# Moving a nineteenth table from gathers to the one-hot lookup, and repacking the SBUF scratch to make room

A Trainium2 kernel in raw Bass, reviewed for correctness before it was run.

## The reference

~~~python
import numpy as np
import jax
import jax.numpy as jnp
def _softmax(x, axis=-1):
    return jax.nn.softmax(x, axis=axis)
def _gelu(x):
    return jax.nn.gelu(x, approximate=True)
def _silu(x):
    return jax.nn.silu(x)
def _sigmoid(x):
    return jax.nn.sigmoid(x)
def _layernorm(x, axis=-1, eps=1e-05):
    m = jnp.mean(x, axis=axis, keepdims=True)
    v = jnp.var(x, axis=axis, keepdims=True)
    return (x - m) / jnp.sqrt(v + eps)
def _scatter_add(tgt, idx, src, axis=0):
    return tgt.at[idx].add(src)
def _segment_sum(src, seg, n):
    return jax.ops.segment_sum(src, seg, n)
kernel_name = 'mk_dlrm_tower_d1_rec_r8_5a7e67'
def setup_inputs(seed: int=0):
    np.random.seed(seed)
    _w = jnp.asarray
    def _rec_inputs():
        import jax
        import jax.numpy as jnp
        _tk = jax.random.key(seed)
        dense_ctx = jax.random.normal(jax.random.fold_in(_tk, 190), (2048, 16), jnp.float32)
        ids = jnp.stack([jax.random.randint(jax.random.fold_in(_tk, 200 + f), (2048,), 0, v, jnp.int32) for f, v in enumerate([1000, 12500, 125000, 1000, 1000, 1000, 1000, 1000, 1250, 125000, 1250, 1250, 12500, 125000, 1250, 125000, 125000, 1000, 1000, 12500, 1250, 1250, 1000, 1250, 12500, 12500, 1000, 1250, 12500, 12500, 125000, 1000])], axis=1)
        tbl_0 = 0.05 * jax.random.normal(jax.random.fold_in(_tk, 500 + 0), (1000, 16), jnp.float32)
        tbl_1 = 0.05 * jax.random.normal(jax.random.fold_in(_tk, 500 + 1), (12500, 16), jnp.float32)
        tbl_2 = 0.05 * jax.random.normal(jax.random.fold_in(_tk, 500 + 2), (125000, 16), jnp.float32)
        tbl_3 = 0.05 * jax.random.normal(jax.random.fold_in(_tk, 500 + 3), (1000, 16), jnp.float32)
        tbl_4 = 0.05 * jax.random.normal(jax.random.fold_in(_tk, 500 + 4), (1000, 16), jnp.float32)
        tbl_5 = 0.05 * jax.random.normal(jax.random.fold_in(_tk, 500 + 5), (1000, 16), jnp.float32)
        tbl_6 = 0.05 * jax.random.normal(jax.random.fold_in(_tk, 500 + 6), (1000, 16), jnp.float32)
        tbl_7 = 0.05 * jax.random.normal(jax.random.fold_in(_tk, 500 + 7), (1000, 16), jnp.float32)
        tbl_8 = 0.05 * jax.random.normal(jax.random.fold_in(_tk, 500 + 8), (1250, 16), jnp.float32)
        tbl_9 = 0.05 * jax.random.normal(jax.random.fold_in(_tk, 500 + 9), (125000, 16), jnp.float32)
        tbl_10 = 0.05 * jax.random.normal(jax.random.fold_in(_tk, 500 + 10), (1250, 16), jnp.float32)
        tbl_11 = 0.05 * jax.random.normal(jax.random.fold_in(_tk, 500 + 11), (1250, 16), jnp.float32)
        tbl_12 = 0.05 * jax.random.normal(jax.random.fold_in(_tk, 500 + 12), (12500, 16), jnp.float32)
        tbl_13 = 0.05 * jax.random.normal(jax.random.fold_in(_tk, 500 + 13), (125000, 16), jnp.float32)
        tbl_14 = 0.05 * jax.random.normal(jax.random.fold_in(_tk, 500 + 14), (1250, 16), jnp.float32)
        tbl_15 = 0.05 * jax.random.normal(jax.random.fold_in(_tk, 500 + 15), (125000, 16), jnp.float32)
        tbl_16 = 0.05 * jax.random.normal(jax.random.fold_in(_tk, 500 + 16), (125000, 16), jnp.float32)
        tbl_17 = 0.05 * jax.random.normal(jax.random.fold_in(_tk, 500 + 17), (1000, 16), jnp.float32)
        tbl_18 = 0.05 * jax.random.normal(jax.random.fold_in(_tk, 500 + 18), (1000, 16), jnp.float32)
        tbl_19 = 0.05 * jax.random.normal(jax.random.fold_in(_tk, 500 + 19), (12500, 16), jnp.float32)
        tbl_20 = 0.05 * jax.random.normal(jax.random.fold_in(_tk, 500 + 20), (1250, 16), jnp.float32)
        tbl_21 = 0.05 * jax.random.normal(jax.random.fold_in(_tk, 500 + 21), (1250, 16), jnp.float32)
        tbl_22 = 0.05 * jax.random.normal(jax.random.fold_in(_tk, 500 + 22), (1000, 16), jnp.float32)
        tbl_23 = 0.05 * jax.random.normal(jax.random.fold_in(_tk, 500 + 23), (1250, 16), jnp.float32)
        tbl_24 = 0.05 * jax.random.normal(jax.random.fold_in(_tk, 500 + 24), (12500, 16), jnp.float32)
        tbl_25 = 0.05 * jax.random.normal(jax.random.fold_in(_tk, 500 + 25), (12500, 16), jnp.float32)
        tbl_26 = 0.05 * jax.random.normal(jax.random.fold_in(_tk, 500 + 26), (1000, 16), jnp.float32)
        tbl_27 = 0.05 * jax.random.normal(jax.random.fold_in(_tk, 500 + 27), (1250, 16), jnp.float32)
        tbl_28 = 0.05 * jax.random.normal(jax.random.fold_in(_tk, 500 + 28), (12500, 16), jnp.float32)
        tbl_29 = 0.05 * jax.random.normal(jax.random.fold_in(_tk, 500 + 29), (12500, 16), jnp.float32)
        tbl_30 = 0.05 * jax.random.normal(jax.random.fold_in(_tk, 500 + 30), (125000, 16), jnp.float32)
        tbl_31 = 0.05 * jax.random.normal(jax.random.fold_in(_tk, 500 + 31), (1000, 16), jnp.float32)
        _rk = jax.random.fold_in(_tk, 7)
        W_top1 = 0.0441942 * jax.random.normal(jax.random.fold_in(_tk, 801), (512, 512), jnp.float32)
        W_top2 = 0.0441942 * jax.random.normal(jax.random.fold_in(_tk, 802), (512, 256), jnp.float32)
        W_top3 = 0.0625 * jax.random.normal(jax.random.fold_in(_tk, 803), (256, 1), jnp.float32)
        b_top1 = jnp.zeros((512,), jnp.float32)
        b_top2 = jnp.zeros((256,), jnp.float32)
        return (dense_ctx, ids, tbl_0, tbl_1, tbl_2, tbl_3, tbl_4, tbl_5, tbl_6, tbl_7, tbl_8, tbl_9, tbl_10, tbl_11, tbl_12, tbl_13, tbl_14, tbl_15, tbl_16, tbl_17, tbl_18, tbl_19, tbl_20, tbl_21, tbl_22, tbl_23, tbl_24, tbl_25, tbl_26, tbl_27, tbl_28, tbl_29, tbl_30, tbl_31, W_top1, b_top1, W_top2, b_top2, W_top3)
    dense_ctx, ids, tbl_0, tbl_1, tbl_2, tbl_3, tbl_4, tbl_5, tbl_6, tbl_7, tbl_8, tbl_9, tbl_10, tbl_11, tbl_12, tbl_13, tbl_14, tbl_15, tbl_16, tbl_17, tbl_18, tbl_19, tbl_20, tbl_21, tbl_22, tbl_23, tbl_24, tbl_25, tbl_26, tbl_27, tbl_28, tbl_29, tbl_30, tbl_31, W_top1, b_top1, W_top2, b_top2, W_top3 = _rec_inputs()
    def _L0_rec_setup():
        import jax, jax.numpy as jnp
        import numpy as np
        def _pair_indices(num_fields: int):
            row, col = ([], [])
            for i in range(num_fields - 1):
                for j in range(i + 1, num_fields):
                    row.append(i)
                    col.append(j)
            return (np.asarray(row, dtype=np.int32), np.asarray(col, dtype=np.int32))
        key = jax.random.key(seed)
        B, F, D = (2048, 32, 16)
        x = jax.random.normal(key, (B, F, D), dtype=jnp.float32)
        return {'x': x}
    _L0_rec_all = _L0_rec_setup()
    _L0_rec_in = {k: v for k, v in _L0_rec_all.items() if k in ()}
    del _L0_rec_all
    return {'dense_ctx': dense_ctx, 'ids': ids, 'tbl_0': tbl_0, 'tbl_1': tbl_1, 'tbl_2': tbl_2, 'tbl_3': tbl_3, 'tbl_4': tbl_4, 'tbl_5': tbl_5, 'tbl_6': tbl_6, 'tbl_7': tbl_7, 'tbl_8': tbl_8, 'tbl_9': tbl_9, 'tbl_10': tbl_10, 'tbl_11': tbl_11, 'tbl_12': tbl_12, 'tbl_13': tbl_13, 'tbl_14': tbl_14, 'tbl_15': tbl_15, 'tbl_16': tbl_16, 'tbl_17': tbl_17, 'tbl_18': tbl_18, 'tbl_19': tbl_19, 'tbl_20': tbl_20, 'tbl_21': tbl_21, 'tbl_22': tbl_22, 'tbl_23': tbl_23, 'tbl_24': tbl_24, 'tbl_25': tbl_25, 'tbl_26': tbl_26, 'tbl_27': tbl_27, 'tbl_28': tbl_28, 'tbl_29': tbl_29, 'tbl_30': tbl_30, 'tbl_31': tbl_31, 'W_top1': W_top1, 'b_top1': b_top1, 'W_top2': W_top2, 'b_top2': b_top2, 'W_top3': W_top3}
def reference(dense_ctx, ids, tbl_0, tbl_1, tbl_2, tbl_3, tbl_4, tbl_5, tbl_6, tbl_7, tbl_8, tbl_9, tbl_10, tbl_11, tbl_12, tbl_13, tbl_14, tbl_15, tbl_16, tbl_17, tbl_18, tbl_19, tbl_20, tbl_21, tbl_22, tbl_23, tbl_24, tbl_25, tbl_26, tbl_27, tbl_28, tbl_29, tbl_30, tbl_31, W_top1, b_top1, W_top2, b_top2, W_top3):
    import jax
    import jax.numpy as jnp
    def _L0_rec_ref(x):
        import jax, jax.numpy as jnp
        import numpy as np
        def _pair_indices(num_fields: int):
            row, col = ([], [])
            for i in range(num_fields - 1):
                for j in range(i + 1, num_fields):
                    row.append(i)
                    col.append(j)
            return (np.asarray(row, dtype=np.int32), np.asarray(col, dtype=np.int32))
        num_fields = x.shape[1]
        row, col = _pair_indices(num_fields)
        return jnp.sum(x[:, row, :] * x[:, col, :], axis=2)
    e = jnp.stack([tbl_0[ids[:, 0]], tbl_1[ids[:, 1]], tbl_2[ids[:, 2]], tbl_3[ids[:, 3]], tbl_4[ids[:, 4]], tbl_5[ids[:, 5]], tbl_6[ids[:, 6]], tbl_7[ids[:, 7]], tbl_8[ids[:, 8]], tbl_9[ids[:, 9]], tbl_10[ids[:, 10]], tbl_11[ids[:, 11]], tbl_12[ids[:, 12]], tbl_13[ids[:, 13]], tbl_14[ids[:, 14]], tbl_15[ids[:, 15]], tbl_16[ids[:, 16]], tbl_17[ids[:, 17]], tbl_18[ids[:, 18]], tbl_19[ids[:, 19]], tbl_20[ids[:, 20]], tbl_21[ids[:, 21]], tbl_22[ids[:, 22]], tbl_23[ids[:, 23]], tbl_24[ids[:, 24]], tbl_25[ids[:, 25]], tbl_26[ids[:, 26]], tbl_27[ids[:, 27]], tbl_28[ids[:, 28]], tbl_29[ids[:, 29]], tbl_30[ids[:, 30]], tbl_31[ids[:, 31]]], axis=1)
    z = _L0_rec_ref(e)
    z = z.reshape(z.shape[0], -1)
    h = jnp.concatenate([z, dense_ctx], axis=1)
    h = jnp.maximum(h @ W_top1 + b_top1, 0.0)
    h = jnp.maximum(h @ W_top2 + b_top2, 0.0)
    y = h @ W_top3
    return y
_drawn_inputs = setup_inputs
def setup_inputs(seed=0):
    import zlib
    import numpy as np
    out = dict(_drawn_inputs(seed))
    spreads = {'b_top1': (0.0, 0.1), 'b_top2': (0.0, 0.1)}
    factors = {'tbl_0': 4.938,
     'tbl_1': 4.823,
     'tbl_2': 4.627,
     'tbl_3': 4.486,
     'tbl_4': 3.969,
     'tbl_5': 5.084,
     'tbl_6': 4.379,
     'tbl_7': 4.032,
     'tbl_8': 4.652,
     'tbl_9': 4.4,
     'tbl_10': 4.424,
     'tbl_11': 4.3,
     'tbl_12': 4.211,
     'tbl_13': 4.053,
     'tbl_14': 4.747,
     'tbl_15': 4.431,
     'tbl_16': 4.121,
     'tbl_17': 4.773,
     'tbl_18': 4.191,
     'tbl_19': 4.4,
     'tbl_20': 4.221,
     'tbl_21': 4.446,
     'tbl_22': 4.568,
     'tbl_23': 4.702,
     'tbl_24': 4.664,
     'tbl_25': 4.218,
     'tbl_26': 4.504,
     'tbl_27': 4.493,
     'tbl_28': 4.703,
     'tbl_29': 4.443,
     'tbl_30': 4.5,
     'tbl_31': 4.818}
    for name, (base, spread) in spreads.items():
        noise = np.random.default_rng([zlib.crc32(name.encode()), seed]).standard_normal(out[name].shape)
        drawn = base * np.exp(spread * noise) if base else spread * noise
        out[name] = jnp.asarray(drawn.astype(out[name].dtype))
    for name, factor in factors.items():
        out[name] = (out[name] * factor).astype(out[name].dtype)
    return out
~~~

## The kernel before

This version passed the check below.

~~~python
P = 128
SPAN = 256
MOST_ROWS = 1280
MOST_SMALL = 18
def field_order(sizes):
    small = sorted((f for f, v in enumerate(sizes) if v <= MOST_ROWS), key=lambda f: (-(-sizes[f] // SPAN), f))
    small = small[:MOST_SMALL]
    return small, [f for f in range(len(sizes)) if f not in small]
def shifted_pairs(fields):
    return [(i, (i + k) % fields) for k in range(1, fields // 2 + 1)
            for i in range(fields if 2 * k < fields else fields // 2)]
def build(nc, dense, ids_flat, ids_small, ids_large, large, tbl, widths, w1, b1, w2, b2, w3, consts, out):
    import concourse.bass as bass
    from concourse import mybir
    from contextlib import ExitStack
    fp32, fp32r, bf16, i32 = mybir.dt.float32, mybir.dt.float32r, mybir.dt.bfloat16, mybir.dt.int32
    ALU, ACT = mybir.AluOpType, mybir.ActivationFunctionType
    B, L = ids_large.shape
    S = len(widths)
    F = S + L
    D = large[0].shape[1]
    DENSE = dense.shape[1]
    H1, H2 = w2.shape
    TILES = B // P
    GT = 4
    GROUPS = TILES // GT
    GB = GT * P
    HB = 2 * P
    HALVES = B // HB
    AHEAD = GT - 1
    KEEP_AHEAD = AHEAD - 1
    NPAIR = F * (F - 1) // 2
    KT1, KT2, KT3 = (NPAIR + DENSE) // P, H1 // P, H2 // P
    WRAP = F // 2
    ROW = F * D
    SHIFTS = P // F
    CAND = sum(widths)
    HIGHS = max(widths) // D
    FEW = min(widths) // D
    N_FEW = sum(w == FEW * D for w in widths)
    COLS_FEW = N_FEW * FEW * D
    OFF = [sum(widths[:f]) for f in range(S)]
    ctx = ExitStack()
    with ctx:
        def sb(name, shape, dt=fp32):
            return ctx.enter_context(nc.sbuf_tensor(name, shape, dt))
        def pb(name, shape):
            return ctx.enter_context(nc.psum_tensor(name, shape, fp32))
        def sem(name):
            return ctx.enter_context(nc.semaphore(name))
        w1_sb = sb("w1_sb", [P, 2, KT1 * H1], fp32r)
        w2_sb = sb("w2_sb", [P, 2, KT2 * H2], fp32r)
        feat = sb("feat", [P, 2, 2, KT1, GB], fp32r)
        h1 = sb("h1", [P, 2, KT2, GB], fp32r)
        h1_whole = [sb(f"h1_whole{s}", [P, GB]) for s in range(2)]
        w3_sb = sb("w3_sb", [P, KT3])
        b1_sb = sb("b1_sb", [P, KT2])
        b2_sb = sb("b2_sb", [P, KT3])
        consts_sb = sb("consts_sb", [P, consts.shape[1]])
        ident = consts_sb[:, 0:P]
        low_no = consts_sb[:, P:P + 2]
        high_no = consts_sb[:, P + 2:P + 2 + HIGHS]
        idx = [sb(f"idx{s}", [P, L], i32) for s in range(GT)]
        emb = [sb(f"emb{s}", [P, (F + WRAP) * D]) for s in range(GT)]
        prod = sb("prod", [P, KT1, P * D])
        h2 = sb("h2", [P, KT3, GB])
        y_all = sb("y_all", [1, B])
        dense_all = sb("dense_all", [P, TILES, DENSE])
        ids_f = sb("ids_f", [P, S * B // P], i32)
        low_b = sb("low_b", [P, S * B // P], bf16)
        ids_s = sb("ids_s", [P, TILES, S], i32)
        mask = sb("mask", [P, TILES * S, HIGHS])
        masked = sb("masked", [P, CAND])
        low_all = sb("low_all", [P, S * HB], bf16)
        onehot = [sb(f"onehot{s}", [P, 2, S * HB], bf16) for s in range(2)]
        parts = sb("parts", [P, 3, 2 * CAND], bf16)
        prod_flat = prod[:, :, :].rearrange("p k c -> p (k c)")
        tbl_sb = prod_flat[:, 0:2 * CAND]
        rest = prod_flat[:, 2 * CAND:4 * CAND]
        w1_whole = prod_flat[:, 4 * CAND:4 * CAND + KT1 * H1]
        w2_whole = prod_flat[:, 4 * CAND + KT1 * H1:4 * CAND + KT1 * H1 + KT2 * H2]
        low_dram = nc.dram_tensor("low_dram", (S * B,), bf16).ap()
        cand = pb("cand", [P, 3 * 512])
        pairsT = [pb(f"pairsT{s}", [P, KT1, P]) for s in range(2)]
        dense_ps = [pb(f"dense_ps{s}", [P, GB]) for s in range(2)]
        y_ps = pb("y_ps", [P, GB])
        prep_in = sem("prep_in")
        tbl_in = sem("tbl_in")
        weights_in = sem("weights_in")
        small_in = sem("small_in")
        dense_in = sem("dense_in")
        idx_in = [sem(f"idx_in{s}") for s in range(GT)]
        gathered = [sem(f"gathered{s}") for s in range(GT)]
        low_int = sem("low_int")
        low_ready = sem("low_ready")
        low_stored = sem("low_stored")
        low_in = sem("low_in")
        high_ready = sem("high_ready")
        part_ready = [sem(f"part_ready{k}") for k in range(2)]
        rest_ready = [sem(f"rest_ready{k}") for k in range(2)]
        onehot_ready = sem("onehot_ready")
        cand_ready = sem("cand_ready")
        mask_ready = sem("mask_ready")
        cand_used = sem("cand_used")
        kept = sem("kept")
        wrapped = sem("wrapped")
        multiplied = sem("multiplied")
        prod_used = sem("prod_used")
        tiles_started = sem("tiles_started")
        weight_part = sem("weight_part")
        dense_placed = sem("dense_placed")
        feat_first = sem("feat_first")
        feat_out = sem("feat_out")
        h1_first = sem("h1_first")
        h1_whole_out = sem("h1_whole_out")
        h1_out = sem("h1_out")
        dense_done = sem("dense_done")
        dense_out = sem("dense_out")
        y_done = sem("y_done")
        y_out = sem("y_out")
        stored = [sem(f"stored{s}") for s in range(2)]
        ND = KT2 + KT3
        block = ctx.enter_context(nc.Block())
        @block.sync
        def _(sp):
            idx_t = ids_large.rearrange("(t p) f -> t p f", p=P)
            sp.dma_start(idx[0][:, :], idx_t[0, :, :]).then_inc(idx_in[0], 16)
            sp.dma_start(ids_f[:, :], ids_flat).then_inc(prep_in, 16)
            for t in range(1, GT):
                sp.dma_start(idx[t][:, :], idx_t[t, :, :]).then_inc(idx_in[t], 16)
            sp.wait_ge(low_ready, 1)
            sp.dma_start(low_dram.rearrange("(p c) -> p c", p=P), low_b[:, :]).then_inc(low_stored, 16)
            sp.wait_ge(low_stored, 16)
            def load_low(h):
                row = low_dram[h * S * HB:(h + 1) * S * HB]
                sp.dma_start(low_all[:, :], row.partition_broadcast(P)).then_inc(low_in, 16)
            load_low(0)
            sp.dma_start(consts_sb[:, :], consts).then_inc(prep_in, 16)
            sp.dma_start(ids_s[:, :, :], ids_small.rearrange("(t p) f -> p t f", p=P)).then_inc(prep_in, 16)
            sp.dma_start(dense_all[:, :, :], dense.rearrange("(t p) f -> p t f", p=P)).then_inc(dense_in, 16)
            sp.dma_start(w1_whole.rearrange("p (k n) -> p k n", k=KT1),
                         w1.rearrange("(k p) n -> p k n", p=P)).then_inc(weights_in, 16)
            sp.dma_start(w2_whole.rearrange("p (k n) -> p k n", k=KT2),
                         w2.rearrange("(k p) n -> p k n", p=P)).then_inc(weights_in, 16)
            sp.dma_start(w3_sb[:, :], w3).then_inc(small_in, 16)
            sp.dma_start(b1_sb[:, :], b1).then_inc(small_in, 16)
            sp.dma_start(b2_sb[:, :], b2).then_inc(small_in, 16)
            for h in range(1, HALVES):
                sp.wait_ge(onehot_ready, 2 * h)
                load_low(h)
                for t in (2 * h, 2 * h + 1):
                    if t >= GT:
                        sp.wait_ge(gathered[t % GT], t // GT * 16 * L)
                        sp.dma_start(idx[t % GT][:, :], idx_t[t, :, :]).then_inc(idx_in[t % GT], 16)
            out_g = out.rearrange("(g b) o -> g o b", g=GROUPS)
            for g in range(GROUPS):
                sp.wait_ge(y_out, g + 1)
                sp.dma_start(out_g[g, :, :], y_all[0:1, g * GB:(g + 1) * GB]).then_inc(stored[g % 2], 16)
            for s in range(2):
                sp.wait_ge(stored[s], GROUPS // 2 * 16)
        @block.gpsimd
        def _(pool):
            def gather(g, q):
                pool.wait_ge(multiplied, g * (GT * KT1) + KT1 * (q + 1))
                pool.wait_ge(idx_in[q], g * 16 + 16)
                pool.sem_inc(tiles_started, 1)
                for f in range(L):
                    nc.gpsimd.indirect_dma_start(
                        out=emb[q][:, (S + f) * D:(S + f + 1) * D], out_offset=None, in_=large[f],
                        in_offset=bass.IndirectOffsetOnAxis(ap=idx[q][:, f:f + 1], axis=0),
                    ).then_inc(gathered[q], 16)
            gather(0, 0)
            pool.wait_ge(weight_part, 2)
            for w, whole in ((w1_sb, w1_whole), (w2_sb, w2_whole)):
                nc.gpsimd.tensor_tensor(w[:, 1, :], whole, w[:, 0, :].bitcast(fp32), ALU.subtract).then_inc(weight_part, 1)
            for q in range(1, GT):
                gather(0, q)
            with pool.Fori(1, GROUPS) as g:
                for q in range(GT):
                    gather(g, q)
        def window(t, first, step, count, size):
            a = t[:, :]
            return bass.AP(a.tensor, a.offset + first, [list(a.ap[0]), [step, count], [1, size]])
        @block.vector
        def _(dve):
            dve.sem_inc(multiplied, GT * KT1)
            dve.wait_ge(prep_in, 16)
            nc.vector.tensor_single_scalar(ids_f[:, :], ids_f[:, :], SPAN - 1, ALU.bitwise_and).then_inc(low_int, 1)
            dve.wait_ge(low_int, 1)
            nc.vector.tensor_copy(low_b[:, :], ids_f[:, :]).then_inc(low_ready, 1)
            def make_onehot(half, s):
                dve.wait_ge(low_in, half * 16 + 16)
                for k in range(2):
                    nc.vector.tensor_single_scalar(onehot[s][:, k, :], low_all[:, :], low_no[:, k:k + 1],
                                                   ALU.is_equal).then_inc(onehot_ready, 1)
            def keep(t, q):
                e = emb[q]
                kinds = [(0, N_FEW, 0, FEW), (N_FEW, S - N_FEW, COLS_FEW, HIGHS)]
                tile_mask = mask[:, :, :].rearrange("p (t f) h -> p t f h", f=S)[:, t, :, :]
                dve.wait_ge(cand_used, t + 2)
                for f0, n, c0, m in kinds:
                    last = nc.vector.tensor_tensor(
                        masked[:, c0:c0 + n * m * D].rearrange("p (f h d) -> p f h d", h=m, d=D),
                        masked[:, c0:c0 + n * m * D].rearrange("p (f h d) -> p f h d", h=m, d=D),
                        tile_mask[:, f0:f0 + n, 0:m].unsqueeze(3).to_broadcast([P, n, m, D]), ALU.mult)
                last.then_inc(mask_ready, 1)
                dve.wait_ge(mask_ready, t + 2)
                for f0, n, c0, m in kinds:
                    last = nc.vector.tensor_reduce(
                        e[:, f0 * D:(f0 + n) * D].rearrange("p (f d) -> p f d", d=D),
                        masked[:, c0:c0 + n * m * D].rearrange("p (f h d) -> p f d h", h=m, d=D),
                        mybir.AxisListType.X, ALU.add)
                last.then_inc(kept, 1)
            def multiply(t, q, k):
                e = emb[q]
                dve.wait_ge(prod_used, t * KT1 + (k + 1))
                first = (k * SHIFTS + 1) * D
                whole = SHIFTS if k < KT1 - 1 else SHIFTS - 1
                last = nc.vector.tensor_tensor(
                    prod[:, k, 0:whole * ROW].rearrange("p (k r) -> p k r", r=ROW),
                    window(e, 0, 0, whole, ROW), window(e, first, D, whole, ROW), ALU.mult)
                if whole < SHIFTS:
                    last = nc.vector.tensor_tensor(prod[:, k, whole * ROW:whole * ROW + ROW // 2],
                                                   e[:, 0:ROW // 2], e[:, ROW // 2:ROW], ALU.mult)
                last.then_inc(multiplied, 1)
            def second_feat(t, g, q):
                dve.wait_ge(feat_first, t + 1)
                at = slice(q * P, (q + 1) * P)
                nc.vector.tensor_tensor(feat[:, 1, :, :, at][:, g % 2, :, :], pairsT[q % 2][:, :, :],
                                        feat[:, 0, :, :, at][:, g % 2, :, :].bitcast(fp32), ALU.subtract).then_inc(feat_out, 1)
            def second_h1(G, n):
                dve.wait_ge(h1_first, G * KT2 + (n + 1))
                nc.vector.tensor_tensor(h1[:, 1, n, :], h1_whole[n % 2][:, :], h1[:, 0, n, :].bitcast(fp32),
                                        ALU.subtract).then_inc(h1_out, 1)
            for k in range(2):
                half = slice(k * CAND, (k + 1) * CAND)
                dve.wait_ge(part_ready[k], 1)
                nc.vector.tensor_tensor(rest[:, half], tbl_sb[:, half], parts[:, 0, half], ALU.subtract).then_inc(rest_ready[k], 1)
            for k in range(2):
                half = slice(k * CAND, (k + 1) * CAND)
                dve.wait_ge(rest_ready[k], 1)
                dve.wait_ge(part_ready[k], 2)
                nc.vector.tensor_tensor(parts[:, 2, half], rest[:, half], parts[:, 1, half], ALU.subtract).then_inc(part_ready[k], 1)
            dve.wait_ge(prep_in, 3 * 16)
            make_onehot(0, 0)
            nc.vector.tensor_single_scalar(ids_s[:, :, :], ids_s[:, :, :], SPAN.bit_length() - 1,
                                           ALU.logical_shift_right).then_inc(high_ready, 1)
            dve.wait_ge(high_ready, 1)
            nc.vector.tensor_tensor(
                mask[:, :, :], ids_s[:, :, :].rearrange("p t f -> p (t f)").unsqueeze(2).to_broadcast([P, TILES * S, HIGHS]),
                high_no.unsqueeze(1).to_broadcast([P, TILES * S, HIGHS]), ALU.is_equal).then_inc(mask_ready, 1)
            make_onehot(1, 1)
            dve.wait_ge(mask_ready, 1)
            keep(0, 0)
            def group(g, first, last):
                for q in range(GT):
                    t = g * GT + q
                    dve.wait_ge(wrapped, t + 1)
                    dve.wait_ge(gathered[q], g * (16 * L) + 16 * L)
                    multiply(t, q, 0)
                    multiply(t, q, 1)
                    if q % 2 == 0 and not last:
                        dve.wait_ge(cand_ready, t + 2)
                        make_onehot(g * 2 + (q // 2 + 2), q // 2)
                    if first and q == 0:
                        dve.wait_ge(weight_part, 4)
                    if not first and q == 2:
                        second_h1(g - 1, 0)
                        second_h1(g - 1, 1)
                    multiply(t, q, 2)
                    multiply(t, q, 3)
                    if first and q == 0:
                        nc.vector.memset(prod[:, KT1 - 1, (P - DENSE) * D:P * D], 0.0).then_inc(dense_placed, 1)
                        keep(1, 1)
                    if q:
                        second_feat(t - 1, g, q - 1)
                    elif not first:
                        second_feat(t - 1, g - 1, GT - 1)
                    if not first and q == 2:
                        second_h1(g - 1, 2)
                        second_h1(g - 1, 3)
                    if not (last and q >= 2):
                        keep(t + KEEP_AHEAD, (q + KEEP_AHEAD) % GT)
            group(0, True, False)
            with dve.Fori(1, GROUPS - 1) as g:
                group(g, False, False)
            group(GROUPS - 1, False, True)
            second_feat(TILES - 1, GROUPS - 1, GT - 1)
            for n in range(KT2):
                second_h1(GROUPS - 1, n)
        @block.tensor
        def _(pe):
            pe.sem_inc(prod_used, KT1)
            def look_up(t, q):
                pe.wait_ge(onehot_ready, t + 2 - q % 2)
                pe.wait_ge(cand_used, t + 1)
                s, c = q // 2, (q % 2) * P
                for f in range(S):
                    for k in range(2):
                        for part in range(3):
                            last = nc.tensor.matmul(
                                cand[:, OFF[f]:OFF[f] + widths[f]],
                                onehot[s][:, k, f * HB + c:f * HB + c + P],
                                parts[:, part, k * CAND + OFF[f]:k * CAND + OFF[f] + widths[f]],
                                start=(k == 0 and part == 0), stop=(k == 1 and part == 2))
                last.then_inc(cand_ready, 1)
            def transpose_and_sum(t, q):
                pe.wait_ge(feat_out, t + 1)
                for k in range(KT1):
                    if k == KT1 - 1:
                        pe.wait_ge(dense_placed, t + 2)
                    pe.wait_ge(multiplied, t * KT1 + (GT * KT1 + k + 1))
                    src = prod[:, k, :].rearrange("p (q d) -> p d q", d=D)
                    for d in range(D):
                        last = nc.tensor.matmul(pairsT[q % 2][:, k, :], src[:, d, :], ident, is_transpose=True,
                                                start=(d == 0), stop=(d == D - 1))
                    last.then_inc(prod_used, 1)
            def product(ps, w, x, n, m, kt):
                for k in range(kt):
                    for i, j in ((0, 0), (0, 1), (1, 0)):
                        last = nc.tensor.matmul(ps[:, :], w[:, i, k * n + m * P:k * n + (m + 1) * P], x(j, k),
                                                start=(k + i + j == 0), stop=(k == kt - 1 and i == 1))
                last.then_inc(dense_done, 1)
            def layer_12(G, n):
                pe.wait_ge(dense_out, G * ND + (n + 1))
                if n < KT2:
                    if n == 0:
                        pe.wait_ge(feat_out, G * GT + (GT + 2))
                    product(dense_ps[n % 2], w1_sb, lambda j, k: feat[:, j, :, k, :][:, G % 2, :], H1, n, KT1)
                else:
                    if n == KT2:
                        pe.wait_ge(h1_out, G * KT2 + (KT2 + 2))
                    product(dense_ps[n % 2], w2_sb, lambda j, k: h1[:, j, k, :], H2, n - KT2, KT2)
            def layer_3(G):
                pe.wait_ge(dense_out, G * ND + (ND + 2))
                for k in range(KT3):
                    last = nc.tensor.matmul(y_ps[0:1, :], w3_sb[:, k:k + 1], h2[:, k, :],
                                            start=(k == 0), stop=(k == KT3 - 1))
                last.then_inc(y_done, 1)
            def dense_piece(G, q):
                if q < GT - 1:
                    layer_12(G, 2 * q)
                    layer_12(G, 2 * q + 1)
                else:
                    layer_3(G)
            for k in range(2):
                pe.wait_ge(part_ready[k], 3)
            for t in range(AHEAD):
                look_up(t, t)
            pe.wait_ge(small_in, 3 * 16)
            pe.wait_ge(prep_in, 3 * 16)
            def group(g, first, last):
                for q in range(GT):
                    t = g * GT + q
                    if first and q == 0:
                        transpose_and_sum(t, q)
                        look_up(AHEAD, AHEAD)
                        pe.wait_ge(weight_part, 4)
                        continue
                    if not (last and q):
                        look_up(t + AHEAD, (q + AHEAD) % GT)
                    transpose_and_sum(t, q)
                    if not first:
                        dense_piece(g - 1, q)
            group(0, True, False)
            with pe.Fori(1, GROUPS - 1) as g:
                group(g, False, False)
            group(GROUPS - 1, False, True)
            for q in range(GT):
                dense_piece(GROUPS - 1, q)
        @block.scalar
        def _(act):
            act.sem_inc(feat_out, 2)
            act.sem_inc(cand_used, 1)
            act.sem_inc(dense_out, 2)
            act.sem_inc(h1_out, 2)
            act.dma_start(tbl_sb, tbl).then_inc(tbl_in, 16)
            act.wait_ge(tbl_in, 16)
            for k in range(2):
                half = slice(k * CAND, (k + 1) * CAND)
                nc.scalar.copy(parts[:, 0, half], tbl_sb[:, half]).then_inc(part_ready[k], 1)
            for k in range(2):
                half = slice(k * CAND, (k + 1) * CAND)
                act.wait_ge(rest_ready[k], 1)
                nc.scalar.copy(parts[:, 1, half], rest[:, half]).then_inc(part_ready[k], 1)
            act.wait_ge(weights_in, 2 * 16)
            for w, whole in ((w1_sb, w1_whole), (w2_sb, w2_whole)):
                nc.scalar.copy(w[:, 0, :], whole).then_inc(weight_part, 1)
            def store_cand(t):
                if not (isinstance(t, int) and t == 0):
                    act.wait_ge(kept, t)
                act.wait_ge(cand_ready, t + 1)
                nc.scalar.copy(masked[:, :], cand[:, 0:CAND]).then_inc(cand_used, 1)
            def wrap(t, q):
                act.wait_ge(kept, t + 1)
                nc.scalar.copy(emb[q][:, ROW:ROW + WRAP * D], emb[q][:, 0:WRAP * D]).then_inc(wrapped, 1)
            def place_dense(t):
                act.wait_ge(prod_used, t * KT1 + KT1)
                nc.scalar.copy(prod[:, KT1 - 1, (P - DENSE) * D:P * D].rearrange("p (f d) -> p f d", d=D)[:, :, 0],
                               dense_all[:, t, :]).then_inc(dense_placed, 1)
            def first_feat(t, g, q):
                act.wait_ge(prod_used, t * KT1 + 2 * KT1)
                nc.scalar.copy(feat[:, 0, :, :, q * P:(q + 1) * P][:, g % 2, :, :], pairsT[q % 2][:, :, :]
                               ).then_inc(feat_first, 1)
            def dense_piece(G, q):
                if q < GT - 1:
                    for n in (2 * q, 2 * q + 1):
                        act.wait_ge(dense_done, G * ND + (n + 1))
                        if n < KT2:
                            act.wait_ge(h1_out, G * KT2 + (n + 1))
                            nc.scalar.activation(h1_whole[n % 2][:, :], dense_ps[n % 2][:, :], ACT.Relu,
                                                 bias=b1_sb[:, n:n + 1]).then_inc(dense_out, 1)
                            act.wait_ge(dense_out, G * ND + (n + 3))
                            nc.scalar.copy(h1[:, 0, n, :], h1_whole[n % 2][:, :]).then_inc(h1_first, 1)
                        else:
                            m = n - KT2
                            nc.scalar.activation(h2[:, m, :], dense_ps[n % 2][:, :], ACT.Relu,
                                                 bias=b2_sb[:, m:m + 1]).then_inc(dense_out, 1)
                else:
                    act.wait_ge(y_done, G + 1)
                    nc.scalar.copy(y_all[0:1, bass.ts(G, GB)], y_ps[0:1, :]).then_inc(y_out, 1)
            store_cand(0)
            wrap(0, 0)
            store_cand(1)
            act.wait_ge(dense_in, 16)
            def group(g, first, last):
                for q in range(GT):
                    t = g * GT + q
                    if first and q == 0:
                        act.wait_ge(dense_placed, 1)
                    place_dense(t)
                    if first and q == 0:
                        wrap(1, 1)
                        store_cand(2)
                    if not (last and q >= 2):
                        wrap(t + KEEP_AHEAD, (q + KEEP_AHEAD) % GT)
                    if not (last and q):
                        store_cand(t + AHEAD)
                    first_feat(t, g, q)
                    if not first:
                        dense_piece(g - 1, q)
            act.wait_ge(small_in, 3 * 16)
            group(0, True, False)
            with act.Fori(1, GROUPS - 1) as g:
                group(g, False, False)
            group(GROUPS - 1, False, True)
            for q in range(GT):
                dense_piece(GROUPS - 1, q)
def kernel(**inputs):
    import numpy as np
    import concourse.bacc as bacc
    from concourse import mybir
    from concourse.bass_utils import run_bass_kernel_spmd as run
    ids = np.asarray(inputs["ids"])
    B, F = ids.shape
    tables = [np.asarray(inputs[f"tbl_{f}"]) for f in range(F)]
    D = tables[0].shape[1]
    small, large = field_order([t.shape[0] for t in tables])
    order = small + large
    row_of = {}
    for i in range(F - 1):
        for j in range(i + 1, F):
            row_of[i, j] = len(row_of)
    w1 = np.asarray(inputs["W_top1"])
    rows = [row_of[min(order[i], order[j]), max(order[i], order[j])] for i, j in shifted_pairs(F)]
    rows += range(len(rows), w1.shape[0])
    highs = [-(-tables[f].shape[0] // SPAN) for f in small]
    blocks = []
    for f, n in zip(small, highs):
        padded = np.zeros((n * SPAN, D), np.float32)
        padded[:tables[f].shape[0]] = tables[f]
        blocks.append(padded.reshape(n, 2, P, D).transpose(2, 1, 0, 3).reshape(P, 2, n * D))
    tbl = np.concatenate(blocks, axis=2)
    HB = 2 * P
    ids_flat = np.ascontiguousarray(ids[:, small].reshape(B // HB, HB, len(small)).transpose(0, 2, 1)).reshape(P, -1)
    consts = np.zeros((P, P + 2 + max(highs)), np.float32)
    consts[:, :P] = np.eye(P, dtype=np.float32)
    consts[:, P] = np.arange(P)
    consts[:, P + 1] = np.arange(P, 2 * P)
    consts[:, P + 2:] = np.arange(max(highs))
    b1, b2, w3 = (np.asarray(inputs[k]) for k in ("b_top1", "b_top2", "W_top3"))
    host = {
        "dense": np.asarray(inputs["dense_ctx"]),
        "ids_flat": ids_flat,
        "ids_small": np.ascontiguousarray(ids[:, small]),
        "ids_large": np.ascontiguousarray(ids[:, large]),
        "tbl": tbl.reshape(P, -1),
        "w1": np.ascontiguousarray(w1[rows]),
        "b1": np.ascontiguousarray(b1.reshape(-1, P).T),
        "w2": np.asarray(inputs["W_top2"]),
        "b2": np.ascontiguousarray(b2.reshape(-1, P).T),
        "w3": np.ascontiguousarray(w3.reshape(-1, P).T),
        "consts": consts,
    }
    names = list(host)
    for f in large:
        host[f"tbl_{f}"] = tables[f]
    nc = bacc.Bacc("TRN2", target_bir_lowering=False, num_devices=1)
    ap = {k: nc.dram_tensor(f"in_{k}", v.shape, mybir.dt.from_np(v.dtype), kind="ExternalInput").ap()
          for k, v in host.items()}
    out = nc.dram_tensor("out_y", (B, 1), mybir.dt.float32, kind="ExternalOutput").ap()
    build(nc, ap["dense"], ap["ids_flat"], ap["ids_small"], ap["ids_large"], [ap[f"tbl_{f}"] for f in large],
          ap["tbl"], [n * D for n in highs], ap["w1"], ap["b1"], ap["w2"], ap["b2"], ap["w3"], ap["consts"], out)
    r = run(nc, [{f"in_{k}": v for k, v in host.items()}], core_ids=[0])
    return r.results[0]["out_y"]
~~~

## The change

All eight 1250-row tables, with the eleven 1000-row ones, now go through the one-hot matmul lookup, so each tile needs 13 indirect gathers instead of 14. The wider candidate set needs SBUF. The table remainder is therefore computed in place in `tbl_sb`, the weight staging moves down inside `prod`, `ids_f` becomes a view of `prod`, and the output row shrinks to one group's buffer guarded by `stored`. The first index load moves to the Activation queue so that gathers can start while SP loads the ids.

~~~diff
--- before.py
+++ after.py
@@ -1,8 +1,8 @@
 P = 128
 SPAN = 256
 MOST_ROWS = 1280
-MOST_SMALL = 18
+MOST_SMALL = 19
 def field_order(sizes):
     small = sorted((f for f, v in enumerate(sizes) if v <= MOST_ROWS), key=lambda f: (-(-sizes[f] // SPAN), f))
     small = small[:MOST_SMALL]
     return small, [f for f in range(len(sizes)) if f not in small]
@@ -63,11 +63,10 @@
         idx = [sb(f"idx{s}", [P, L], i32) for s in range(GT)]
         emb = [sb(f"emb{s}", [P, (F + WRAP) * D]) for s in range(GT)]
         prod = sb("prod", [P, KT1, P * D])
         h2 = sb("h2", [P, KT3, GB])
-        y_all = sb("y_all", [1, B])
+        y = sb("y", [1, GB])
         dense_all = sb("dense_all", [P, TILES, DENSE])
-        ids_f = sb("ids_f", [P, S * B // P], i32)
         low_b = sb("low_b", [P, S * B // P], bf16)
         ids_s = sb("ids_s", [P, TILES, S], i32)
         mask = sb("mask", [P, TILES * S, HIGHS])
         masked = sb("masked", [P, CAND])
@@ -75,11 +74,11 @@
         onehot = [sb(f"onehot{s}", [P, 2, S * HB], bf16) for s in range(2)]
         parts = sb("parts", [P, 3, 2 * CAND], bf16)
         prod_flat = prod[:, :, :].rearrange("p k c -> p (k c)")
         tbl_sb = prod_flat[:, 0:2 * CAND]
-        rest = prod_flat[:, 2 * CAND:4 * CAND]
-        w1_whole = prod_flat[:, 4 * CAND:4 * CAND + KT1 * H1]
-        w2_whole = prod_flat[:, 4 * CAND + KT1 * H1:4 * CAND + KT1 * H1 + KT2 * H2]
+        w1_whole = prod_flat[:, 2 * CAND:2 * CAND + KT1 * H1]
+        w2_whole = prod_flat[:, 2 * CAND + KT1 * H1:2 * CAND + KT1 * H1 + KT2 * H2]
+        ids_f = prod_flat[:, 2 * CAND + KT1 * H1 + KT2 * H2:2 * CAND + KT1 * H1 + KT2 * H2 + S * B // P].bitcast(i32)
         low_dram = nc.dram_tensor("low_dram", (S * B,), bf16).ap()
         cand = pb("cand", [P, 3 * 512])
         pairsT = [pb(f"pairsT{s}", [P, KT1, P]) for s in range(2)]
         dense_ps = [pb(f"dense_ps{s}", [P, GB]) for s in range(2)]
@@ -117,16 +116,15 @@
         dense_done = sem("dense_done")
         dense_out = sem("dense_out")
         y_done = sem("y_done")
         y_out = sem("y_out")
-        stored = [sem(f"stored{s}") for s in range(2)]
+        stored = sem("stored")
         ND = KT2 + KT3
         block = ctx.enter_context(nc.Block())
         @block.sync
         def _(sp):
             idx_t = ids_large.rearrange("(t p) f -> t p f", p=P)
-            sp.dma_start(idx[0][:, :], idx_t[0, :, :]).then_inc(idx_in[0], 16)
-            sp.dma_start(ids_f[:, :], ids_flat).then_inc(prep_in, 16)
+            sp.dma_start(ids_f, ids_flat).then_inc(prep_in, 16)
             for t in range(1, GT):
                 sp.dma_start(idx[t][:, :], idx_t[t, :, :]).then_inc(idx_in[t], 16)
             sp.wait_ge(low_ready, 1)
             sp.dma_start(low_dram.rearrange("(p c) -> p c", p=P), low_b[:, :]).then_inc(low_stored, 16)
@@ -154,11 +152,10 @@
                         sp.dma_start(idx[t % GT][:, :], idx_t[t, :, :]).then_inc(idx_in[t % GT], 16)
             out_g = out.rearrange("(g b) o -> g o b", g=GROUPS)
             for g in range(GROUPS):
                 sp.wait_ge(y_out, g + 1)
-                sp.dma_start(out_g[g, :, :], y_all[0:1, g * GB:(g + 1) * GB]).then_inc(stored[g % 2], 16)
-            for s in range(2):
-                sp.wait_ge(stored[s], GROUPS // 2 * 16)
+                sp.dma_start(out_g[g, :, :], y[:, :]).then_inc(stored, 16)
+            sp.wait_ge(stored, GROUPS * 16 + 16)
         @block.gpsimd
         def _(pool):
             def gather(g, q):
                 pool.wait_ge(multiplied, g * (GT * KT1) + KT1 * (q + 1))
@@ -184,11 +181,11 @@
         @block.vector
         def _(dve):
             dve.sem_inc(multiplied, GT * KT1)
             dve.wait_ge(prep_in, 16)
-            nc.vector.tensor_single_scalar(ids_f[:, :], ids_f[:, :], SPAN - 1, ALU.bitwise_and).then_inc(low_int, 1)
+            nc.vector.tensor_single_scalar(ids_f, ids_f, SPAN - 1, ALU.bitwise_and).then_inc(low_int, 1)
             dve.wait_ge(low_int, 1)
-            nc.vector.tensor_copy(low_b[:, :], ids_f[:, :]).then_inc(low_ready, 1)
+            nc.vector.tensor_copy(low_b[:, :], ids_f).then_inc(low_ready, 1)
             def make_onehot(half, s):
                 dve.wait_ge(low_in, half * 16 + 16)
                 for k in range(2):
                     nc.vector.tensor_single_scalar(onehot[s][:, k, :], low_all[:, :], low_no[:, k:k + 1],
@@ -234,14 +231,14 @@
                                         ALU.subtract).then_inc(h1_out, 1)
             for k in range(2):
                 half = slice(k * CAND, (k + 1) * CAND)
                 dve.wait_ge(part_ready[k], 1)
-                nc.vector.tensor_tensor(rest[:, half], tbl_sb[:, half], parts[:, 0, half], ALU.subtract).then_inc(rest_ready[k], 1)
+                nc.vector.tensor_tensor(tbl_sb[:, half], tbl_sb[:, half], parts[:, 0, half], ALU.subtract).then_inc(rest_ready[k], 1)
             for k in range(2):
                 half = slice(k * CAND, (k + 1) * CAND)
                 dve.wait_ge(rest_ready[k], 1)
                 dve.wait_ge(part_ready[k], 2)
-                nc.vector.tensor_tensor(parts[:, 2, half], rest[:, half], parts[:, 1, half], ALU.subtract).then_inc(part_ready[k], 1)
+                nc.vector.tensor_tensor(parts[:, 2, half], tbl_sb[:, half], parts[:, 1, half], ALU.subtract).then_inc(part_ready[k], 1)
             dve.wait_ge(prep_in, 3 * 16)
             make_onehot(0, 0)
             nc.vector.tensor_single_scalar(ids_s[:, :, :], ids_s[:, :, :], SPAN.bit_length() - 1,
                                            ALU.logical_shift_right).then_inc(high_ready, 1)
@@ -373,17 +370,19 @@
             act.sem_inc(feat_out, 2)
             act.sem_inc(cand_used, 1)
             act.sem_inc(dense_out, 2)
             act.sem_inc(h1_out, 2)
+            act.sem_inc(stored, 16)
+            act.dma_start(idx[0][:, :], ids_large[0:P, :]).then_inc(idx_in[0], 16)
             act.dma_start(tbl_sb, tbl).then_inc(tbl_in, 16)
             act.wait_ge(tbl_in, 16)
             for k in range(2):
                 half = slice(k * CAND, (k + 1) * CAND)
                 nc.scalar.copy(parts[:, 0, half], tbl_sb[:, half]).then_inc(part_ready[k], 1)
             for k in range(2):
                 half = slice(k * CAND, (k + 1) * CAND)
                 act.wait_ge(rest_ready[k], 1)
-                nc.scalar.copy(parts[:, 1, half], rest[:, half]).then_inc(part_ready[k], 1)
+                nc.scalar.copy(parts[:, 1, half], tbl_sb[:, half]).then_inc(part_ready[k], 1)
             act.wait_ge(weights_in, 2 * 16)
             for w, whole in ((w1_sb, w1_whole), (w2_sb, w2_whole)):
                 nc.scalar.copy(w[:, 0, :], whole).then_inc(weight_part, 1)
             def store_cand(t):
@@ -417,9 +416,10 @@
                             nc.scalar.activation(h2[:, m, :], dense_ps[n % 2][:, :], ACT.Relu,
                                                  bias=b2_sb[:, m:m + 1]).then_inc(dense_out, 1)
                 else:
                     act.wait_ge(y_done, G + 1)
-                    nc.scalar.copy(y_all[0:1, bass.ts(G, GB)], y_ps[0:1, :]).then_inc(y_out, 1)
+                    act.wait_ge(stored, G * 16 + 16)
+                    nc.scalar.copy(y[:, :], y_ps[0:1, :]).then_inc(y_out, 1)
             store_cand(0)
             wrap(0, 0)
             store_cand(1)
             act.wait_ge(dense_in, 16)
~~~

## The check

The check is the build for the chip, then a run in the instruction-level simulator with its race detector on. The run must end, and the outputs must be finite and agree with the reference within bounds. The ways it can end:

A. it passes
B. a data race: two accesses to the same memory (SBUF, PSUM or DRAM) that nothing orders, a PSUM bank conflict among them
C. a semaphore race: a wait that different increments can meet, or an increment or clear that is not ordered with a wait and can change what the wait sees
D. deadlock or hang: instructions wait on each other for ever, whether the build finds the cycle, the simulator stops, or the run times out
E. NaN or inf turns up in an output or on the way
F. wrong values: finite, but they differ from the reference by more than the check allows
G. a read of memory that was never written or still holds another tile's data, or an access out of bounds
H. the build refuses the kernel: no space, an operand or instruction that the hardware rules do not allow, or a check of the builder such as low-precision accumulation
I. the chip stops the program with an error

## The review, before the run

**Sizes.** There are 11 tables of 4 highs and 8 of 5 highs, so S = 19, L = 13 and CAND = (44+40)·16 = 1344.
- PSUM: `cand` holds 1536 columns. Its bank edges at 512 = 8·64 and 1024 = 704+4·80 fall on field edges, so no matmul crosses a bank. Banks total 3+2+2+1 = 8.
- SBUF: the buffers sum to about 208,900 bytes per partition. The old kernel took about 211,900, and about 212,992 are usable. It fits.

**Layout of `prod_flat` (8192 columns; slice k is 2048k to 2048k+2047).**
- `tbl_sb` is 0–2687.
- `w1_whole` is 2688–4735.
- `w2_whole` is 4736–5759.
- `ids_f` is 5760–6063.

These are mutually disjoint. What matters is when `multiply` first writes each slice.

**Slice 0, columns 0–2047.** This overlaps only `tbl_sb`. ACT's reads end before `part_ready[k]` reaches 2, which DVE awaits. DVE's own reads come earlier in its order, and its later wait for `high_ready` ≥ 1 covers them. Safe.

**Slice 1, columns 2048–4095. This is the place that deserves the least trust.** It used to lie over `tbl_sb` and `rest`, and weight staging began at 4·1264 = 5056, in slice 2. Now 1408 columns of `w1_whole` (2688–4095) lie in slice 1.

The DVE group still runs `multiply(t, q, 0)` and `multiply(t, q, 1)` before `if first and q == 0: dve.wait_ge(weight_part, 4)`. That wait protects only slices 2 and 3. `w1_whole` has two readers to order against `multiply(0, 0, 1)`:
- ACT's `nc.scalar.copy(w[:, 0, :], whole)` precedes `wrap(0, 0)` in ACT's stream, and DVE waits `wrapped` ≥ 1. Ordered.
- Pool's `nc.gpsimd.tensor_tensor(w[:, 1, :], whole, ...)` runs after `gather(0, 0)` and `weight_part` ≥ 2. Its completion is the third `weight_part` increment.

Before `multiply(0, 0, 1)` writes, DVE has waited on these:
- `prep_in`, `low_int`, `part_ready`, `rest_ready`, `low_in`, `high_ready` and `mask_ready`;
- `cand_used` ≥ 2 and `wrapped` ≥ 1;
- `gathered[0]` ≥ 208, which comes from the 13 gathers Pool issues before the subtraction;
- `prod_used` ≥ 2, met by PE's opening `sem_inc` of 4.

ACT and PE do not wait for Pool's subtraction on the paths behind those values either. Nothing orders Pool's read of columns 2688–4095 before DVE's write.

Timing may favour Pool. Its pass over 2048 columns starts as ACT finishes the weight copies, while DVE still needs `store_cand(0)`, `keep(0, 0)`, `wrap(0, 0)` and one multiply. That is luck rather than an edge. If DVE won, the low part of W1 would be garbage. A race detector should report the pair. Moving the `weight_part` wait ahead of `multiply(t, q, 1)` in the first tile would close it.

**Slice 2.** `w1_whole`'s tail, `w2_whole` and `ids_f` are overwritten only after `weight_part` ≥ 4. `ids_f`'s last reader is DVE's own `tensor_copy`, long before; it raises `low_ready`, which SP awaits before the load behind `low_in`, so DVE's wait for `low_in` covers it. Safe.

**In-place remainder.** DVE overwrites half k only after `part_ready[k]` ≥ 1. ACT rereads it after `rest_ready[k]`, and DVE's last subtraction awaits `part_ready[k]` ≥ 2. The two halves are disjoint. Safe.

**`y` and `stored`.** ACT's opening increment gives 16, and the copy for group G waits G·16+16. The store of group G waits `y_out` ≥ G+1. The final wait of 80 equals 16 + 4·16. The reuse of `y` is ordered. Presetting a DMA semaphore from ACT is unusual, since the Trainium skill's DMA page asks for zero at first DMA use. All increments are nevertheless ordered with the waits.

**`idx_in[0]`.** ACT supplies the first 16. SP's next load of `idx[0]` waits `gathered[0]` ≥ 208, which follows Pool's wait for 16. Ordered.

**Other shapes.** `keep` covers 704 + 640 = 1344 columns. The small embeddings fill 0–303 and the gathers 304–511. `wrap` reads 0–255, all kept fields. `low_dram` halves are 4864 elements, and 38912/128 = 304 matches `low_b`. The numerics are unchanged.

**Deadlock.** Apart from the `y` handshake, which cannot cycle, no new wait was added.

Chances: A 8%, B 82%, C 3%, D 1%, E 1%, F 2%, G 1%, H 2%, I 0%.
Forecast: B.

## The result

The version failed with a data race.

~~~text
RaceCondition: Single-core race (core 0)
WRITE(prod) without proper synchronization with prior op READ(prod) which is Pool instruction #19, but this WRITE is only synchronized with Pool instructions through #4.
Prior Instruction I-160 :  PL TensorTensor wait:S[weight_part]>=2 out=[dt.float32r@w1_sb_set+2048:[[4096, 128], [1, 2048]]] in=[dt.float32@prod_set+2688:[[8192, 128], [1, 2048]], dt.float32@w1_sb_set:[[4096, 128], [1, 2048]]] op=AluOpType.subtract  update:S[weight_part]++1
Current Instruction I-512 : DVE TensorTensor wait:S[prod_used]>=2 out=[dt.float32@prod_set+2048:[[8192, 128], [1, 2048]]] in=[dt.float32@emb0_set:[[768, 128], [0, 4], [1, 512]], dt.float32@emb0_set+80:[[768, 128], [16, 4], [1, 512]]] op=AluOpType.mult  update:S[multiplied]++1
~~~

## The repair

A later version passed the same check. Against the failing version:

~~~diff
--- before.py
+++ after.py
@@ -75,9 +75,12 @@
         parts = sb("parts", [P, 3, 2 * CAND], bf16)
         prod_flat = prod[:, :, :].rearrange("p k c -> p (k c)")
         tbl_sb = prod_flat[:, 0:2 * CAND]
-        w1_whole = prod_flat[:, 2 * CAND:2 * CAND + KT1 * H1]
-        w2_whole = prod_flat[:, 2 * CAND + KT1 * H1:2 * CAND + KT1 * H1 + KT2 * H2]
-        ids_f = prod_flat[:, 2 * CAND + KT1 * H1 + KT2 * H2:2 * CAND + KT1 * H1 + KT2 * H2 + S * B // P].bitcast(i32)
+        W1_AT = 2 * P * D
+        W2_AT = W1_AT + KT1 * H1
+        IDS_AT = W2_AT + KT2 * H2
+        w1_whole = prod_flat[:, W1_AT:W2_AT]
+        w2_whole = prod_flat[:, W2_AT:IDS_AT]
+        ids_f = prod_flat[:, IDS_AT:IDS_AT + S * B // P].bitcast(i32)
         low_dram = nc.dram_tensor("low_dram", (S * B,), bf16).ap()
         cand = pb("cand", [P, 3 * 512])
         pairsT = [pb(f"pairsT{s}", [P, KT1, P]) for s in range(2)]
~~~

## Why

**The fault.** The change removed `rest` and put the weight staging straight after `tbl_sb`:

`w1_whole = prod_flat[:, 2 * CAND:2 * CAND + KT1 * H1]`

With CAND = 1344, `w1_whole` occupies columns 2688 to 4735 of `prod`. Slice k of `prod` occupies columns 2048·k to 2048·k+2047, so slice 1 runs from 2048 to 4095. The two share columns 2688 to 4095, which is 1408 columns.

In the version before, CAND was 1264 and `w1_whole` began at 4·1264 = 5056, inside slice 2. Slice 1 then lay only over `tbl_sb` and `rest`.

The guard did not move with the staging. In the first tile, DVE runs `multiply(t, q, 0)` and `multiply(t, q, 1)`, and only later reaches:

`if first and q == 0: dve.wait_ge(weight_part, 4)`

That wait covers slices 2 and 3 alone.

**The message, line by line.**
- The prior instruction is Pool's low-part subtraction. It waits `weight_part` ≥ 2, reads 2048 columns from `prod_set+2688`, and writes `w1_sb_set+2048`.
- The current instruction writes 2048 columns from `prod_set+2048`. Its second input starts at `emb0_set+80`, which is (1·4+1)·16, so k = 1. It waits `prod_used` ≥ 2, which is t·KT1 + k + 1 with t = 0. It is `multiply(0, 0, 1)`.

**Why nothing orders them.** The subtraction announces its end only through `weight_part`, as the third increment. Neither DVE, nor ACT or PE on the paths behind the values DVE has waited for, waits for that value by then. `wrapped` ≥ 1 covers ACT's weight copies, which precede `wrap(0, 0)`. `gathered[0]` ≥ 208 covers the 13 gathers, which Pool issues before the subtraction. The message agrees: the write is synchronized with Pool only through #4, while the read is #19.

**The repair.** `W1_AT = 2 * P * D` is 4096, the first column of slice 2. `w1_whole` becomes 4096 to 6143, exactly slice 2. `W2_AT` is 6144, so `w2_whole` is 6144 to 7167. `IDS_AT` is 7168, so `ids_f` ends at 7471, inside the 8192 columns.

Every staged weight now lies in slices 2 and 3, where the existing wait for `weight_part` ≥ 4 precedes the first write by `multiply`. Slice 1 now overlaps only the tail of `tbl_sb`, columns 2048 to 2687. Its last ACT read is covered by `part_ready[k]` ≥ 2, and its last DVE read, which stands earlier in DVE's own order, by DVE's later wait for `high_ready` ≥ 1.

This cures the fault: the two instructions no longer touch common columns. `W1_AT` is the essential value. `W2_AT` and `IDS_AT` must follow because the longer offset would otherwise run `w1_whole` into `w2_whole` and `ids_f`; as names they are only bookkeeping. The wider lookup, the in-place remainder, the single `y` row and the moved index load all stayed and passed.

**Not settled.** The run stopped at the race, so it does not show whether the values would have been wrong. The numbering behind #4 is not shown. Moving the `weight_part` wait ahead of `multiply(t, q, 1)` should also order the pair, at the cost of an earlier stall; not run.

## On a chip

Harm is possible. By the code, if DVE's product reached the shared 1408 columns before Pool had read them, the low part of those W1 entries would be computed from products instead of weights, giving wrong values with nothing in the code to signal it. The Trainium skill's architecture overview calls unsynchronised access to the same memory by independent engines a real hazard; whether DVE would ever win on a chip is not shown.

## The review in hindsight

The review was right in letter, place and cause. The deciding step was to recompute the offsets in `prod` with CAND = 1344 and lay them against the slice edges, which showed 2688 to 4095 inside slice 1. It then listed what DVE had waited for before `multiply(0, 0, 1)` and found no edge from Pool's subtraction. It also split the two readers of `w1_whole` correctly: ACT's copy is ordered through `wrapped`, Pool's is not.

It did not let the likely timing close the question, calling it "luck rather than an edge".

One sentence is too broad. "If DVE won, the low part of W1 would be garbage" holds at most for the 1408 shared columns of the 2048 staged per partition; the other 640 lie in slice 2 behind the wait. Its proposed cure, an earlier wait, differs from the repair, which moves the memory instead; the earlier wait is not run.

## What to carry to other kernels

When scratch is overlaid on a buffer that is later written slice by slice, recompute every offset against the slice edges whenever a size or the packing changes, because each wait protects only the slices written after it. List every reader of the moved scratch separately: here ACT's read was ordered and Pool's read of the same columns was not. A semaphore from an engine's earlier instruction, such as its gathers, does not cover a later one. Tying the offset to the slice size, as `2 * P * D` does, keeps the staged weights out of slices 0 and 1 when the table size changes; that `tbl_sb` still ends at or below that offset, and that the last view still ends inside the buffer, has to be checked again.
